# A change to a kernel

A Trainium2 kernel in Tile. Each change is traced through the code before it is run; then its result is given, and at the end why.

## The inputs

From the reference program:

~~~python
kernel_name = 'mk_xattn_ffn_d1_seqx_r2_272f84'
~~~

The reference program's inputs, by name, type and shape:

~~~text
x: float32 [2, 1024, 2048]
ctx_4096: float32 [2, 2048, 2048]
L0_xattn_x1_scale: float32 [1]
L0_xattn_x1_zp: float32 [1]
L0_xattn_x2_scale: float32 [1]
L0_xattn_x2_zp: float32 [1]
L0_ffn_W_base: float32 [2048, 2048]
L0_ffn_b_base: float32 [2048]
L0_ffn_W_router: float32 [8, 2048]
L0_ffn_lora_A: float32 [8, 16, 2048]
L0_ffn_lora_B: float32 [8, 2048, 16]
~~~

## The kernel

This version passes the check below.

~~~python
from contextlib import ExitStack
import concourse.bass as bass
import concourse.tile as tile
from concourse import bass_isa, mybir
from concourse._compat import with_exitstack
from concourse.masks import make_identity
F32 = mybir.dt.float32
F16 = mybir.dt.float16
I32 = mybir.dt.int32
U32 = mybir.dt.uint32
U8 = mybir.dt.uint8
AF = mybir.ActivationFunctionType
ALU = mybir.AluOpType
AX = mybir.AxisListType
PSUM = bass.MemoryType.PSUM
P = 128
NB = 2
T = 1024
D = 2048
O = 2048
E = 8
R = 16
KT = D // P
NT = T // P
C = 512
NC = O // C
ER = E * R
AR = ER + E
EPS = 1e-5
YS = 256.0
@with_exitstack
def xattn_ffn_kernel(ctx, tc, x, cx, scal, wT, bias, arT, bT, out):
    nc = tc.nc
    const = ctx.enter_context(tc.tile_pool(name="const", bufs=1))
    pool = ctx.enter_context(tc.tile_pool(name="pool", bufs=1))
    small = ctx.enter_context(tc.tile_pool(name="small", bufs=3))
    psum = ctx.enter_context(tc.tile_pool(name="psum", bufs=1, space=PSUM))
    def mm_psum(name):
        return psum.tile([P, C], F32, tag="mm", bufs=5, name=name)
    def st(shape, dt, name):
        return pool.tile(shape, dt, tag="st", bufs=5, name=name)
    sc = const.tile([P, 4], F32)
    nc.scalar.dma_start(sc, scal)
    z1 = sc[:, 1:2]
    z2 = sc[:, 3:4]
    rec = const.tile([P, 2], F32)
    nc.vector.reciprocal(rec[:, 0:1], sc[:, 0:1])
    nc.vector.reciprocal(rec[:, 1:2], sc[:, 2:3])
    r1 = rec[:, 0:1]
    r2 = rec[:, 1:2]
    s12 = const.tile([P, 1], F32)
    nc.vector.tensor_tensor(s12, sc[:, 0:1], sc[:, 2:3], ALU.mult)
    nz2 = const.tile([P, 1], F32)
    nc.vector.tensor_scalar(nz2, z2, -1.0, None, ALU.mult)
    magic = const.tile([P, 1], I32)
    nc.gpsimd.memset(magic, 0x5F3759DF)
    iota = const.tile([P, E], F32)
    for e in range(E):
        nc.gpsimd.memset(iota[:, e : e + 1], float(e))
    ident = const.tile([P, P], F16)
    make_identity(nc, ident)
    ones = const.tile([P, P], F32)
    nc.gpsimd.memset(ones, 1.0)
    def rstd_of(mv, name):
        hv = small.tile([P, 1], F32, tag="hv", name=f"hv_{name}")
        nc.vector.tensor_scalar(hv, mv[:, 1:2], EPS, -0.5, ALU.add, ALU.mult)
        v = small.tile([P, 1], F32, tag="v", name=f"v_{name}")
        nc.vector.tensor_scalar(v, mv[:, 1:2], EPS, None, ALU.add)
        h = small.tile([P, 1], I32, tag="ih", name=f"ih_{name}")
        nc.vector.tensor_scalar(h, v.bitcast(I32), 1, None, ALU.logical_shift_right)
        r = small.tile([P, 1], F32, tag="r", name=f"r_{name}")
        nc.vector.tensor_tensor(r.bitcast(I32), magic, h, ALU.subtract)
        t = small.tile([P, 1], F32, tag="t", name=f"t_{name}")
        for _ in range(4):
            nc.vector.tensor_scalar(t, r, r, hv, ALU.mult, ALU.mult)
            nc.vector.tensor_scalar(r, t, 1.5, r, ALU.add, ALU.mult)
        return r
    def stats_aggr(bst, name):
        mv = small.tile([P, 2], F32, tag="mv", name=f"mv_{name}")
        nc.vector.bn_aggr(mv, bst)
        return mv
    def load_x(b, i):
        xt = pool.tile([P, D], F32, tag="x", bufs=8, name=f"x_{b}_{i}")
        rows = x[b, i * P : (i + 1) * P, :]
        if b == 0 and i == 0:
            for c in range(NC):
                nc.sync.dma_start(
                    xt[:, c * C : (c + 1) * C], rows[:, c * C : (c + 1) * C]
                )
        else:
            nc.sync.dma_start(xt, rows)
        return xt
    def ln1(b, i, xt):
        n = f"{b}_{i}"
        bst = small.tile([P, NC, 6], F32, tag="bst", name=f"bst_{n}")
        for c in range(NC):
            nc.vector.bn_stats(bst[:, c], xt[:, c * C : (c + 1) * C])
        mv = stats_aggr(bst, n)
        r = rstd_of(mv, n)
        a = small.tile([P, 1], F32, tag="a", name=f"a_{n}")
        nc.vector.tensor_tensor(a, r, r1, ALU.mult)
        ma = small.tile([P, 1], F32, tag="ma", name=f"ma_{n}")
        nc.vector.tensor_tensor(ma, mv[:, 0:1], a, ALU.mult)
        cc = small.tile([P, 1], F32, tag="cc", name=f"cc_{n}")
        nc.vector.tensor_tensor(cc, z1, ma, ALU.subtract)
        q8 = pool.tile([P, D], U8, tag="q8", bufs=1, name=f"q8_{n}")
        nc.scalar.activation(q8, xt, AF.Identity, bias=cc, scale=a)
        qn = st([P, D], F16, f"qn_{n}")
        nc.vector.tensor_scalar(qn, q8, z1, None, ALU.subtract)
        at = pool.tile([P, KT, P], F16, tag="yt", bufs=17, name=f"at_{n}")
        nc.sync.dma_start_transpose(at, qn)
        return at
    def load_b(b, c):
        pieces = []
        for j in range(4):
            bp = pool.tile([P, 4, C], F16, tag="wt", bufs=10, name=f"b_{b}_{c}_{j}")
            for h in range(2):
                k0 = j * 4 + h * 2
                s = st([P, 2, C], F32, f"bs_{b}_{c}_{j}_{h}")
                nc.sync.dma_start(
                    s,
                    cx[b, k0 * P : (k0 + 2) * P, c * C : (c + 1) * C].rearrange(
                        "(k p) n -> p k n", p=P
                    ),
                )
                u = pool.tile([P, 2, C], U8, tag="u8", bufs=2, name=f"u_{b}_{c}_{j}_{h}")
                nc.vector.tensor_scalar(u, s, r2, z2, ALU.mult, ALU.add)
                nc.scalar.activation(
                    bp[:, h * 2 : h * 2 + 2, :], u, AF.Identity, bias=nz2
                )
            pieces.append(bp)
        return pieces
    def gemm1(b, i, c, xt, at, bp):
        ps = mm_psum(f"g1_{b}_{i}_{c}")
        for k in range(KT):
            nc.tensor.matmul(
                ps, at[:, k, :], bp[k // 4][:, k % 4, :], start=k == 0, stop=k == KT - 1
            )
        xs = xt[:, c * C : (c + 1) * C]
        nc.vector.scalar_tensor_tensor(xs, ps, s12, xs, ALU.mult, ALU.add)
    def pow2(dst, src):
        i = small.tile([P, 1], I32, tag="p2", name=f"p2_{pow2.n}")
        pow2.n += 1
        nc.vector.tensor_scalar(
            i, src.bitcast(I32), 24, 23, ALU.logical_shift_right, ALU.logical_shift_left
        )
        nc.vector.tensor_scalar(dst.bitcast(I32), i, float(64 << 23), None, ALU.add)
    pow2.n = 0
    ar = const.tile([P, KT, 2 * AR], F16)
    pA = const.tile([P, 1], F32)
    pR = const.tile([P, 1], F32)
    lB = const.tile([P, 1], F32)
    lfac = const.tile([P, 1], F32)
    def prep_lora():
        ps = psum.tile([P, C], F32, tag="mm", bufs=5, name="arn")
        def load_a(q, n):
            s = st([P, 4, AR], F32, f"a32_{n}_{q}")
            nc.sync.dma_start(
                s, arT[q * 4 * P : (q + 1) * 4 * P, :].rearrange("(k p) n -> p k n", p=P)
            )
            return s
        for q in range(4):
            s = load_a(q, 0)
            nc.scalar.activation(s, s, AF.Square)
            for k in range(4):
                nc.tensor.matmul(
                    ps[:, :AR],
                    ones,
                    s[:, k, :],
                    start=q + k == 0,
                    stop=q + k == 6,
                )
        m = small.tile([P, 2], F32, tag="mx", name="mxa")
        nc.vector.tensor_reduce(m[:, 0:1], ps[:, :ER], AX.X, ALU.max)
        nc.vector.tensor_reduce(m[:, 1:2], ps[:, ER:AR], AX.X, ALU.max)
        pow2(pA, m[:, 0:1])
        pow2(pR, m[:, 1:2])
        g = small.tile([P, 2], F32, tag="mx", name="ga")
        nc.vector.reciprocal(g[:, 0:1], pA)
        nc.vector.reciprocal(g[:, 1:2], pR)
        nc.vector.tensor_scalar(g, g, 2.0**13, None, ALU.mult)
        nc.vector.tensor_scalar(lfac, pR, 2.0**-13 / YS, None, ALU.mult)
        for q in range(4):
            s = load_a(q, 1)
            ks = slice(q * 4, q * 4 + 4)
            for j, (lo, hi) in enumerate(((0, ER), (ER, AR))):
                nc.scalar.activation(
                    ar[:, ks, lo:hi], s[:, :, lo:hi], AF.Copy, scale=g[:, j : j + 1]
                )
                nc.vector.scalar_tensor_tensor(
                    ar[:, ks, AR + lo : AR + hi],
                    s[:, :, lo:hi],
                    g[:, j : j + 1],
                    ar[:, ks, lo:hi],
                    ALU.mult,
                    ALU.subtract,
                )
    b_max = const.tile([P, 1], F32)
    def prep_bmax():
        m = small.tile([P, NC], F32, tag="bm", name="bm")
        for c in range(NC):
            s = st([P, C], F32, f"bms_{c}")
            nc.sync.dma_start(s, bT[:, c * C : (c + 1) * C])
            nc.vector.tensor_reduce(
                m[:, c : c + 1], s, AX.X, ALU.max, apply_absolute_value=True
            )
        m1 = small.tile([P, 1], F32, tag="bm1", name="bm1")
        nc.vector.tensor_reduce(m1, m, AX.X, ALU.max)
        nc.gpsimd.partition_all_reduce(b_max, m1, P, bass_isa.ReduceOp.max)
        i = small.tile([P, 1], I32, tag="p2", name="p2b")
        nc.vector.tensor_scalar(
            i, b_max.bitcast(I32), 0x7F800000, 1 << 23, ALU.bitwise_and, ALU.bitwise_or
        )
        pb = small.tile([P, 1], F32, tag="pb", name="pb")
        nc.vector.tensor_tensor(pb, i.bitcast(F32), pA, ALU.mult)
        nc.vector.reciprocal(lB, pb)
        nc.vector.tensor_scalar(lB, lB, 2.0**14, None, ALU.mult)
    gW = const.tile([P, NC], F32)
    uW = const.tile([P, NC], F32)
    sB = const.tile([P, NC], F32)
    def w_norm(c):
        acc = small.tile([P, 8], F32, tag="wacc", name=f"wacc_{c}")
        for j in range(8):
            s = st([P, 2, C], F32, f"wn_{c}_{j}")
            nc.sync.dma_start(
                s,
                wT[j * 2 * P : (j + 1) * 2 * P, c * C : (c + 1) * C].rearrange(
                    "(k p) n -> p k n", p=P
                ),
            )
            nc.scalar.activation(s, s, AF.Square, accum_out=acc[:, j : j + 1])
        a1 = small.tile([P, 1], F32, tag="wa1", name=f"wa1_{c}")
        nc.vector.tensor_reduce(a1, acc, AX.X, ALU.add)
        ps = mm_psum(f"wn_{c}")
        nc.tensor.matmul(ps[:, 0:1], ones, a1, start=True, stop=True)
        n2 = small.tile([P, 1], F32, tag="n2", name=f"n2_{c}")
        nc.vector.tensor_copy(n2, ps[:, 0:1])
        pw = small.tile([P, 1], F32, tag="pw", name=f"pw_{c}")
        pow2(pw, n2)
        g = gW[:, c : c + 1]
        nc.vector.reciprocal(g, pw)
        nc.vector.tensor_scalar(g, g, 2.0**13, lB, ALU.mult, ALU.min)
        u = uW[:, c : c + 1]
        nc.vector.reciprocal(u, g)
        nc.vector.tensor_scalar(u, u, 1.0 / YS, None, ALU.mult)
        nc.vector.tensor_tensor(sB[:, c : c + 1], g, pA, ALU.mult)
    def load_w(b, c):
        g = gW[:, c : c + 1]
        his, los = [], []
        for j in range(4):
            hi = pool.tile([P, 4, C], F16, tag="wt", bufs=10, name=f"wh_{b}_{c}_{j}")
            lo = pool.tile([P, 4, C], F16, tag="wt", bufs=10, name=f"wl_{b}_{c}_{j}")
            for h in range(2):
                k0 = j * 4 + h * 2
                s = st([P, 2, C], F32, f"ws_{b}_{c}_{j}_{h}")
                nc.sync.dma_start(
                    s,
                    wT[k0 * P : (k0 + 2) * P, c * C : (c + 1) * C].rearrange(
                        "(k p) n -> p k n", p=P
                    ),
                )
                hs = hi[:, h * 2 : h * 2 + 2, :]
                nc.scalar.activation(hs, s, AF.Copy, scale=g)
                nc.vector.scalar_tensor_tensor(
                    lo[:, h * 2 : h * 2 + 2, :], s, g, hs, ALU.mult, ALU.subtract
                )
            his.append(hi)
            los.append(lo)
        s = st([P, C], F32, f"lbs_{b}_{c}")
        nc.sync.dma_start(s, bT[:, c * C : (c + 1) * C])
        lb = pool.tile([P, 2, C], F16, tag="lb", bufs=2, name=f"lb_{b}_{c}")
        nc.scalar.activation(lb[:, 0], s, AF.Copy, scale=sB[:, c : c + 1])
        nc.vector.scalar_tensor_tensor(
            lb[:, 1], s, sB[:, c : c + 1], lb[:, 0], ALU.mult, ALU.subtract
        )
        bb = pool.tile([P, C], F32, tag="bb", bufs=1, name=f"bb_{b}_{c}")
        nc.sync.dma_start(
            bb,
            bias[c * C : (c + 1) * C].rearrange("(o c) -> o c", o=1).to_broadcast([P, C]),
        )
        return his, los, lb, bb
    def ln2(b, i, xt):
        n = f"2_{b}_{i}"
        bst = small.tile([P, NC, 6], F32, tag="bst", name=f"bst_{n}")
        for c in range(NC):
            nc.vector.bn_stats(bst[:, c], xt[:, c * C : (c + 1) * C])
        mv = stats_aggr(bst, n)
        r = rstd_of(mv, n)
        a = small.tile([P, 1], F32, tag="a", name=f"a_{n}")
        nc.vector.tensor_scalar(a, r, YS, None, ALU.mult)
        hn = st([P, D], F16, f"hn_{n}")
        ln = st([P, D], F16, f"ln_{n}")
        for h in range(2):
            hs = slice(h * (D // 2), (h + 1) * (D // 2))
            y = st([P, D // 2], F32, f"y_{n}_{h}")
            nc.vector.tensor_scalar(y, xt[:, hs], mv[:, 0:1], a, ALU.subtract, ALU.mult)
            nc.scalar.activation(hn[:, hs], y, AF.Copy)
            nc.vector.tensor_tensor(ln[:, hs], y, hn[:, hs], ALU.subtract)
        yh = pool.tile([P, KT, P], F16, tag="yt", bufs=17, name=f"yh_{n}")
        nc.sync.dma_start_transpose(yh, hn)
        yl = pool.tile([P, KT, P], F16, tag="yt", bufs=17, name=f"yl_{n}")
        nc.sync.dma_start_transpose(yl, ln)
        return yh, yl
    def router(b, i, yh, yl):
        n = f"{b}_{i}"
        ph = psum.tile([P, C], F32, tag="h", bufs=2, name=f"ph_{n}")
        for k in range(KT):
            nc.tensor.matmul(
                ph[:, : 2 * AR], yh[:, k, :], ar[:, k, :], start=k == 0, stop=False
            )
        for k in range(KT):
            nc.tensor.matmul(
                ph[:, AR : 2 * AR],
                yl[:, k, :],
                ar[:, k, :AR],
                start=False,
                stop=k == KT - 1,
            )
        lo = pool.tile([P, AR], F32, tag="hlo", bufs=1, name=f"hlo_{n}")
        nc.scalar.activation(lo, ph[:, AR : 2 * AR], AF.Copy)
        hf = pool.tile([P, AR], F32, tag="hf", bufs=2, name=f"hf_{n}")
        nc.vector.tensor_tensor(hf, ph[:, :AR], lo, ALU.add)
        lg = small.tile([P, E], F32, tag="lg", name=f"lg_{n}")
        nc.vector.tensor_scalar(lg, hf[:, ER:AR], lfac, None, ALU.mult)
        mx = small.tile([P, 1], F32, tag="mxl", name=f"mx_{n}")
        nc.vector.tensor_reduce(mx, lg, AX.X, ALU.max, negate=True)
        ex = small.tile([P, E], F32, tag="ex", name=f"ex_{n}")
        ss = small.tile([P, 1], F32, tag="ss", name=f"ss_{n}")
        nc.scalar.activation(ex, lg, AF.Exp, bias=mx, accum_out=ss)
        rs = small.tile([P, 1], F32, tag="rs", name=f"rs_{n}")
        nc.vector.reciprocal(rs, ss)
        pr = small.tile([P, E], F32, tag="pr", name=f"pr_{n}")
        nc.vector.tensor_scalar(pr, ex, rs, None, ALU.mult)
        m8 = small.tile([P, 8], F32, tag="m8", name=f"m8_{n}")
        nc.vector.max(m8, pr)
        i8 = small.tile([P, 8], U32, tag="i8", name=f"i8_{n}")
        nc.vector.max_index(i8, m8, pr)
        fi = small.tile([P, 2], F32, tag="fi", name=f"fi_{n}")
        nc.vector.tensor_copy(fi, i8[:, 0:2])
        dn = small.tile([P, 1], F32, tag="dn", name=f"dn_{n}")
        nc.vector.tensor_tensor(dn, m8[:, 0:1], m8[:, 1:2], ALU.add)
        nc.vector.reciprocal(dn, dn)
        w2 = small.tile([P, 2], F32, tag="w2", name=f"w2_{n}")
        nc.vector.tensor_scalar(w2, m8[:, 0:2], dn, 2.0**-12, ALU.mult, ALU.mult)
        wa = small.tile([P, 2, E], F32, tag="wa", name=f"wa_{n}")
        for j in range(2):
            nc.vector.tensor_scalar(
                wa[:, j], iota, fi[:, j : j + 1], w2[:, j : j + 1], ALU.is_equal, ALU.mult
            )
        we = small.tile([P, E], F32, tag="we", name=f"we_{n}")
        nc.vector.tensor_tensor(we, wa[:, 0], wa[:, 1], ALU.add)
        hw = pool.tile([P, ER], F32, tag="hw", bufs=1, name=f"hw_{n}")
        nc.vector.tensor_tensor(
            hw.rearrange("p (e r) -> p e r", e=E),
            hf[:, :ER].rearrange("p (e r) -> p e r", e=E),
            we.unsqueeze(2).to_broadcast([P, E, R]),
            ALU.mult,
        )
        hh = pool.tile([P, 2, ER], F16, tag="hh", bufs=2, name=f"hh_{n}")
        nc.scalar.activation(hh[:, 0], hw, AF.Copy)
        nc.vector.tensor_tensor(hh[:, 1], hw, hh[:, 0], ALU.subtract)
        pt = psum.tile([P, 2, P], F16, tag="tr", bufs=1, name=f"pt_{n}")
        for j in range(2):
            nc.tensor.transpose(pt[:, j], hh[:, j], ident)
        hT = pool.tile([P, 2, P], F16, tag="hT", bufs=NT, name=f"hT_{n}")
        nc.scalar.activation(hT, pt, AF.Copy)
        return hT
    def gemm2(b, i, c, xt, yh, yl, hT, w):
        his, los, lb, bb = w
        xs = xt[:, c * C : (c + 1) * C]
        nc.vector.tensor_tensor(xs, xs, bb, ALU.add)
        ps = mm_psum(f"g2_{b}_{i}_{c}")
        n = 0
        for a, wt in ((yl, his), (yh, los), (yh, his)):
            for k in range(KT):
                nc.tensor.matmul(
                    ps, a[:, k, :], wt[k // 4][:, k % 4, :], start=n == 0, stop=False
                )
                n += 1
        for j, (p, q) in enumerate(((1, 0), (0, 1), (0, 0))):
            nc.tensor.matmul(ps, hT[:, p], lb[:, q], start=False, stop=j == 2)
        nc.vector.scalar_tensor_tensor(xs, ps, uW[:, c : c + 1], xs, ALU.mult, ALU.add)
        nc.scalar.dma_start(
            out[b, i * P : (i + 1) * P, c * C : (c + 1) * C], xs
        )
    for b in range(NB):
        xt, at = [None] * NT, [None] * NT
        bp = [None] * NC
        def tok(i):
            xt[i] = load_x(b, i)
            at[i] = ln1(b, i, xt[i])
        tok(0)
        bp[0] = load_b(b, 0)
        for i in range(1, NT):
            tok(i)
        for c in range(NC):
            if c:
                bp[c] = load_b(b, c)
            for i in range(NT):
                gemm1(b, i, c, xt[i], at[i], bp[c])
        if b == 0:
            prep_lora()
            prep_bmax()
            w_norm(0)
        w = load_w(b, 0)
        yt = [ln2(b, i, xt[i]) for i in range(NT)]
        hT = [None] * NT
        for c in range(NC):
            for i in range(NT):
                if c == 0:
                    hT[i] = router(b, i, *yt[i])
                gemm2(b, i, c, xt[i], *yt[i], hT[i], w)
            if c + 1 < NC:
                if b == 0:
                    w_norm(c + 1)
                w = load_w(b, c + 1)
_OUTS = [((NB, T, O), "float32")]
def kernel(**inputs):
    import numpy as np
    import concourse.bacc as bacc
    from concourse.bass_utils import run_bass_kernel_spmd
    f = {k: np.asarray(v) for k, v in inputs.items()}
    scal = np.concatenate(
        [
            f["L0_xattn_x1_scale"].reshape(1),
            f["L0_xattn_x1_zp"].reshape(1),
            f["L0_xattn_x2_scale"].reshape(1),
            f["L0_xattn_x2_zp"].reshape(1),
        ]
    )
    arrays = {
        "x": f["x"],
        "cx": f["ctx_4096"],
        "scal": np.broadcast_to(scal, (P, 4)),
        "wT": f["L0_ffn_W_base"].T,
        "bias": f["L0_ffn_b_base"],
        "arT": np.concatenate(
            [f["L0_ffn_lora_A"].reshape(ER, D), f["L0_ffn_W_router"]], axis=0
        ).T,
        "bT": f["L0_ffn_lora_B"].transpose(0, 2, 1).reshape(ER, O),
    }
    nc = bacc.Bacc("TRN2", target_bir_lowering=False, num_devices=1, dynamic_dma_scratch_size=1024)
    feed, args = {}, []
    for name, a in arrays.items():
        a = np.ascontiguousarray(a)
        feed[f"in_{name}_dram"] = a
        args.append(
            nc.dram_tensor(
                f"in_{name}_dram", a.shape, mybir.dt.from_np(a.dtype), kind="ExternalInput"
            ).ap()
        )
    for i, (shape, dtype) in enumerate(_OUTS):
        args.append(
            nc.dram_tensor(
                f"out_{i}_dram", shape, mybir.dt.from_np(np.dtype(dtype)), kind="ExternalOutput"
            ).ap()
        )
    with tile.TileContext(nc) as tc:
        xattn_ffn_kernel(tc, *args)
    r = run_bass_kernel_spmd(nc, [feed], core_ids=[0])
    return r.results[0]["out_0_dram"]
~~~

## The check

Each version is built for the chip and then run in the instruction-level simulator with its race detector on. The run must end, and the outputs must be finite and agree with the reference within bounds. A version can fail by a data race, a semaphore race, a deadlock, NaN or inf, wrong values, a read of memory that it has not written, or a refusal by the build. The simulator fills memory that was never written with NaN and refuses most reads of bytes that still belong to an earlier tile. Tile gives a tile its slot at its first write; tiles of one tag take their slots in the order in which the code first writes them, while other ready work may be reordered; a deadlock over slots is found when the kernel is built. The race detector takes semaphore waits and drains, with what follows from them, as order. Queue order serves between TensorE's matmuls and transposes, except in the row-tile case below; on another engine it does not order a compute instruction's write after an earlier compute instruction's read, whatever the distance. It also counts as data races, when nothing orders them, two engines on one PSUM bank and 32-partition quadrant, reads included; two matmuls from different row tiles of one tiling mode into one bank and quadrant; and two Pool instructions in which different Q7 cores both read or both write the same 16 partitions, the cores being counted from each operand's start partition. A wait on an engine's compute instruction covers its earlier compute instructions. Most reads of SBUF or PSUM bytes last written under another tensor's name are refused, padding included.

## Change 1, to the kernel above

~~~diff
--- before.py
+++ after.py
@@ -3,7 +3,6 @@
 import concourse.tile as tile
 from concourse import bass_isa, mybir
 from concourse._compat import with_exitstack
-from concourse.masks import make_identity
 F32 = mybir.dt.float32
 F16 = mybir.dt.float16
 I32 = mybir.dt.int32
@@ -26,8 +25,12 @@
 NC = O // C
 ER = E * R
 AR = ER + E
+HD = D // 2
+HK = KT // 2
+NP = NT // 2
 EPS = 1e-5
 YS = 256.0
+U_BUFS = 36
 @with_exitstack
 def xattn_ffn_kernel(ctx, tc, x, cx, scal, wT, bias, arT, bT, out):
     nc = tc.nc
@@ -35,10 +38,13 @@
     pool = ctx.enter_context(tc.tile_pool(name="pool", bufs=1))
     small = ctx.enter_context(tc.tile_pool(name="small", bufs=3))
     psum = ctx.enter_context(tc.tile_pool(name="psum", bufs=1, space=PSUM))
+    dram = ctx.enter_context(tc.tile_pool(name="dram", bufs=1, space=bass.MemoryType.DRAM))
     def mm_psum(name):
-        return psum.tile([P, C], F32, tag="mm", bufs=5, name=name)
+        return psum.tile([P, C], F32, tag="mm", bufs=8, name=name)
+    def u_tile(shape, dt, name):
+        return pool.tile(shape, dt, tag="u", bufs=U_BUFS, name=name)
     def st(shape, dt, name):
-        return pool.tile(shape, dt, tag="st", bufs=5, name=name)
+        return pool.tile(shape, dt, tag="st", bufs=4, name=name)
     sc = const.tile([P, 4], F32)
     nc.scalar.dma_start(sc, scal)
     z1 = sc[:, 1:2]
@@ -57,8 +63,6 @@
     iota = const.tile([P, E], F32)
     for e in range(E):
         nc.gpsimd.memset(iota[:, e : e + 1], float(e))
-    ident = const.tile([P, P], F16)
-    make_identity(nc, ident)
     ones = const.tile([P, P], F32)
     nc.gpsimd.memset(ones, 1.0)
     def rstd_of(mv, name):
@@ -80,21 +84,25 @@
         nc.vector.bn_aggr(mv, bst)
         return mv
     def load_x(b, i):
-        xt = pool.tile([P, D], F32, tag="x", bufs=8, name=f"x_{b}_{i}")
-        rows = x[b, i * P : (i + 1) * P, :]
-        if b == 0 and i == 0:
-            for c in range(NC):
-                nc.sync.dma_start(
-                    xt[:, c * C : (c + 1) * C], rows[:, c * C : (c + 1) * C]
-                )
-        else:
-            nc.sync.dma_start(xt, rows)
+        xt = []
+        for h in range(2):
+            t = u_tile([P, HD], F32, f"x_{b}_{i}_{h}")
+            src = x[b, i * P : (i + 1) * P, h * HD : (h + 1) * HD]
+            if b == 0 and i == 0:
+                for c in range(2):
+                    cs = slice(c * C, (c + 1) * C)
+                    nc.sync.dma_start(t[:, cs], src[:, cs])
+            else:
+                nc.sync.dma_start(t, src)
+            xt.append(t)
         return xt
+    def xs_of(xt, c):
+        return xt[c // 2][:, (c % 2) * C : (c % 2 + 1) * C]
     def ln1(b, i, xt):
         n = f"{b}_{i}"
         bst = small.tile([P, NC, 6], F32, tag="bst", name=f"bst_{n}")
         for c in range(NC):
-            nc.vector.bn_stats(bst[:, c], xt[:, c * C : (c + 1) * C])
+            nc.vector.bn_stats(bst[:, c], xs_of(xt, c))
         mv = stats_aggr(bst, n)
         r = rstd_of(mv, n)
         a = small.tile([P, 1], F32, tag="a", name=f"a_{n}")
@@ -103,17 +111,19 @@
         nc.vector.tensor_tensor(ma, mv[:, 0:1], a, ALU.mult)
         cc = small.tile([P, 1], F32, tag="cc", name=f"cc_{n}")
         nc.vector.tensor_tensor(cc, z1, ma, ALU.subtract)
-        q8 = pool.tile([P, D], U8, tag="q8", bufs=1, name=f"q8_{n}")
-        nc.scalar.activation(q8, xt, AF.Identity, bias=cc, scale=a)
+        at = u_tile([P, KT, P], F16, f"at_{n}")
         qn = st([P, D], F16, f"qn_{n}")
-        nc.vector.tensor_scalar(qn, q8, z1, None, ALU.subtract)
-        at = pool.tile([P, KT, P], F16, tag="yt", bufs=17, name=f"at_{n}")
+        for h in range(2):
+            hs = slice(h * HD, (h + 1) * HD)
+            q8 = pool.tile([P, HD], U8, tag="q8", bufs=2, name=f"q8_{n}_{h}")
+            nc.scalar.activation(q8, xt[h], AF.Identity, bias=cc, scale=a)
+            nc.vector.tensor_scalar(qn[:, hs], q8, z1, None, ALU.subtract)
         nc.sync.dma_start_transpose(at, qn)
         return at
     def load_b(b, c):
         pieces = []
         for j in range(4):
-            bp = pool.tile([P, 4, C], F16, tag="wt", bufs=10, name=f"b_{b}_{c}_{j}")
+            bp = u_tile([P, 4, C], F16, f"b_{b}_{c}_{j}")
             for h in range(2):
                 k0 = j * 4 + h * 2
                 s = st([P, 2, C], F32, f"bs_{b}_{c}_{j}_{h}")
@@ -123,7 +133,7 @@
                         "(k p) n -> p k n", p=P
                     ),
                 )
-                u = pool.tile([P, 2, C], U8, tag="u8", bufs=2, name=f"u_{b}_{c}_{j}_{h}")
+                u = pool.tile([P, 2, C], U8, tag="q8", bufs=2, name=f"u_{b}_{c}_{j}_{h}")
                 nc.vector.tensor_scalar(u, s, r2, z2, ALU.mult, ALU.add)
                 nc.scalar.activation(
                     bp[:, h * 2 : h * 2 + 2, :], u, AF.Identity, bias=nz2
@@ -136,7 +146,7 @@
             nc.tensor.matmul(
                 ps, at[:, k, :], bp[k // 4][:, k % 4, :], start=k == 0, stop=k == KT - 1
             )
-        xs = xt[:, c * C : (c + 1) * C]
+        xs = xs_of(xt, c)
         nc.vector.scalar_tensor_tensor(xs, ps, s12, xs, ALU.mult, ALU.add)
     def pow2(dst, src):
         i = small.tile([P, 1], I32, tag="p2", name=f"p2_{pow2.n}")
@@ -152,7 +162,7 @@
     lB = const.tile([P, 1], F32)
     lfac = const.tile([P, 1], F32)
     def prep_lora():
-        ps = psum.tile([P, C], F32, tag="mm", bufs=5, name="arn")
+        ps = mm_psum("arn")
         def load_a(q, n):
             s = st([P, 4, AR], F32, f"a32_{n}_{q}")
             nc.sync.dma_start(
@@ -215,106 +225,154 @@
         nc.vector.tensor_tensor(pb, i.bitcast(F32), pA, ALU.mult)
         nc.vector.reciprocal(lB, pb)
         nc.vector.tensor_scalar(lB, lB, 2.0**14, None, ALU.mult)
-    gW = const.tile([P, NC], F32)
-    uW = const.tile([P, NC], F32)
-    sB = const.tile([P, NC], F32)
-    def w_norm(c):
-        acc = small.tile([P, 8], F32, tag="wacc", name=f"wacc_{c}")
-        for j in range(8):
-            s = st([P, 2, C], F32, f"wn_{c}_{j}")
-            nc.sync.dma_start(
-                s,
-                wT[j * 2 * P : (j + 1) * 2 * P, c * C : (c + 1) * C].rearrange(
-                    "(k p) n -> p k n", p=P
-                ),
-            )
-            nc.scalar.activation(s, s, AF.Square, accum_out=acc[:, j : j + 1])
-        a1 = small.tile([P, 1], F32, tag="wa1", name=f"wa1_{c}")
+    gW = const.tile([P, 2], F32)
+    uW = const.tile([P, 2], F32)
+    sB = const.tile([P, 2], F32)
+    def load_wrow(k, cp, n):
+        s = st([P, HD], F32, n)
+        nc.sync.dma_start(s, wT[k * P : (k + 1) * P, cp * HD : (cp + 1) * HD])
+        return s
+    def w_norm(cp):
+        acc = small.tile([P, KT], F32, tag="wacc", name=f"wacc_{cp}")
+        for k in range(KT):
+            s = load_wrow(k, cp, f"wn_{cp}_{k}")
+            nc.scalar.activation(s, s, AF.Square, accum_out=acc[:, k : k + 1])
+        a1 = small.tile([P, 1], F32, tag="wa1", name=f"wa1_{cp}")
         nc.vector.tensor_reduce(a1, acc, AX.X, ALU.add)
-        ps = mm_psum(f"wn_{c}")
-        nc.tensor.matmul(ps[:, 0:1], ones, a1, start=True, stop=True)
-        n2 = small.tile([P, 1], F32, tag="n2", name=f"n2_{c}")
-        nc.vector.tensor_copy(n2, ps[:, 0:1])
-        pw = small.tile([P, 1], F32, tag="pw", name=f"pw_{c}")
+        n2 = small.tile([P, 1], F32, tag="n2", name=f"n2_{cp}")
+        nc.gpsimd.partition_all_reduce(n2, a1, P, bass_isa.ReduceOp.add)
+        pw = small.tile([P, 1], F32, tag="pw", name=f"pw_{cp}")
         pow2(pw, n2)
-        g = gW[:, c : c + 1]
+        g = gW[:, cp : cp + 1]
         nc.vector.reciprocal(g, pw)
         nc.vector.tensor_scalar(g, g, 2.0**13, lB, ALU.mult, ALU.min)
-        u = uW[:, c : c + 1]
+        u = uW[:, cp : cp + 1]
         nc.vector.reciprocal(u, g)
         nc.vector.tensor_scalar(u, u, 1.0 / YS, None, ALU.mult)
-        nc.vector.tensor_tensor(sB[:, c : c + 1], g, pA, ALU.mult)
-    def load_w(b, c):
-        g = gW[:, c : c + 1]
-        his, los = [], []
-        for j in range(4):
-            hi = pool.tile([P, 4, C], F16, tag="wt", bufs=10, name=f"wh_{b}_{c}_{j}")
-            lo = pool.tile([P, 4, C], F16, tag="wt", bufs=10, name=f"wl_{b}_{c}_{j}")
-            for h in range(2):
-                k0 = j * 4 + h * 2
-                s = st([P, 2, C], F32, f"ws_{b}_{c}_{j}_{h}")
-                nc.sync.dma_start(
-                    s,
-                    wT[k0 * P : (k0 + 2) * P, c * C : (c + 1) * C].rearrange(
-                        "(k p) n -> p k n", p=P
-                    ),
-                )
-                hs = hi[:, h * 2 : h * 2 + 2, :]
-                nc.scalar.activation(hs, s, AF.Copy, scale=g)
-                nc.vector.scalar_tensor_tensor(
-                    lo[:, h * 2 : h * 2 + 2, :], s, g, hs, ALU.mult, ALU.subtract
-                )
-            his.append(hi)
-            los.append(lo)
-        s = st([P, C], F32, f"lbs_{b}_{c}")
-        nc.sync.dma_start(s, bT[:, c * C : (c + 1) * C])
-        lb = pool.tile([P, 2, C], F16, tag="lb", bufs=2, name=f"lb_{b}_{c}")
-        nc.scalar.activation(lb[:, 0], s, AF.Copy, scale=sB[:, c : c + 1])
+        nc.vector.tensor_scalar(sB[:, cp : cp + 1], g, pA, 2.0, ALU.mult, ALU.mult)
+    def split_w(src, cp, n):
+        m = src.shape[-1]
+        w = pool.tile([P, 2, 2 * C], F16, tag="w", bufs=4, name=n)
+        g = gW[:, cp : cp + 1]
+        nc.scalar.activation(w[:, 0, :m], src, AF.Copy, scale=g)
         nc.vector.scalar_tensor_tensor(
-            lb[:, 1], s, sB[:, c : c + 1], lb[:, 0], ALU.mult, ALU.subtract
-        )
-        bb = pool.tile([P, C], F32, tag="bb", bufs=1, name=f"bb_{b}_{c}")
-        nc.sync.dma_start(
-            bb,
-            bias[c * C : (c + 1) * C].rearrange("(o c) -> o c", o=1).to_broadcast([P, C]),
-        )
-        return his, los, lb, bb
+            w[:, 1, :m], src, g, w[:, 0, :m], ALU.mult, ALU.subtract
+        )
+        return w
+    def w_step(b, cp, grp, k):
+        n = f"{b}_{cp}_{grp}_{k}"
+        if grp == 3:
+            s = st([P, C], F32, f"ws_{n}")
+            nc.sync.dma_start(
+                s, wT[(HK + k) * P : (HK + k + 1) * P, cp * HD : cp * HD + C]
+            )
+            return split_w(s, cp, f"w_{n}")
+        top = load_wrow(k, cp, f"wt_{n}")
+        b11, b12 = top[:, :C], top[:, C:]
+        if grp == 0:
+            nc.vector.tensor_tensor(b12, b12, b11, ALU.subtract)
+            return split_w(top, cp, f"w_{n}")
+        if grp == 1:
+            nc.vector.tensor_tensor(b11, b11, b12, ALU.subtract)
+            nc.sync.dma_start(
+                b12, wT[(HK + k) * P : (HK + k + 1) * P, cp * HD + C : (cp + 1) * HD]
+            )
+            nc.vector.tensor_tensor(b11, b11, b12, ALU.add)
+            return split_w(top, cp, f"w_{n}")
+        bot = load_wrow(HK + k, cp, f"wb_{n}")
+        nc.vector.tensor_tensor(bot, bot, top, ALU.subtract)
+        nc.vector.tensor_tensor(bot[:, :C], bot[:, :C], bot[:, C:], ALU.subtract)
+        return split_w(bot, cp, f"w_{n}")
+    def load_lb(b, cp):
+        s = st([P, HD], F32, f"lbs_{b}_{cp}")
+        nc.sync.dma_start(s, bT[:, cp * HD : (cp + 1) * HD])
+        lb = pool.tile([P, 3, 2, C], F16, tag="lb", bufs=1, name=f"lb_{b}_{cp}")
+        g = sB[:, cp : cp + 1]
+        def split(j, src):
+            nc.scalar.activation(lb[:, j, 0], src, AF.Copy, scale=g)
+            nc.vector.scalar_tensor_tensor(
+                lb[:, j, 1], src, g, lb[:, j, 0], ALU.mult, ALU.subtract
+            )
+        split(0, s[:, :C])
+        split(1, s[:, C:])
+        nc.vector.tensor_tensor(s[:, :C], s[:, :C], s[:, C:], ALU.subtract)
+        split(2, s[:, :C])
+        return lb
+    def add_bias(b, cp, xc):
+        for c in range(2):
+            bb = pool.tile([P, C], F32, tag="bb", bufs=1, name=f"bb_{b}_{cp}_{c}")
+            o0 = cp * HD + c * C
+            nc.sync.dma_start(
+                bb,
+                bias[o0 : o0 + C].rearrange("(o c) -> o c", o=1).to_broadcast([P, C]),
+            )
+            for i in range(NT):
+                xs = xc[i][:, c * C : (c + 1) * C]
+                nc.vector.tensor_tensor(xs, xs, bb, ALU.add)
     def ln2(b, i, xt):
         n = f"2_{b}_{i}"
-        bst = small.tile([P, NC, 6], F32, tag="bst", name=f"bst_{n}")
+        bst = small.tile([P, NC, 6], F32, tag="bst2", bufs=NT, name=f"bst_{n}")
         for c in range(NC):
-            nc.vector.bn_stats(bst[:, c], xt[:, c * C : (c + 1) * C])
+            nc.vector.bn_stats(bst[:, c], xs_of(xt, c))
         mv = stats_aggr(bst, n)
         r = rstd_of(mv, n)
-        a = small.tile([P, 1], F32, tag="a", name=f"a_{n}")
+        am = small.tile([P, 2], F32, tag="am", bufs=4, name=f"am_{n}")
+        a = am[:, 0:1]
         nc.vector.tensor_scalar(a, r, YS, None, ALU.mult)
-        hn = st([P, D], F16, f"hn_{n}")
-        ln = st([P, D], F16, f"ln_{n}")
-        for h in range(2):
-            hs = slice(h * (D // 2), (h + 1) * (D // 2))
-            y = st([P, D // 2], F32, f"y_{n}_{h}")
-            nc.vector.tensor_scalar(y, xt[:, hs], mv[:, 0:1], a, ALU.subtract, ALU.mult)
-            nc.scalar.activation(hn[:, hs], y, AF.Copy)
-            nc.vector.tensor_tensor(ln[:, hs], y, hn[:, hs], ALU.subtract)
-        yh = pool.tile([P, KT, P], F16, tag="yt", bufs=17, name=f"yh_{n}")
-        nc.sync.dma_start_transpose(yh, hn)
-        yl = pool.tile([P, KT, P], F16, tag="yt", bufs=17, name=f"yl_{n}")
-        nc.sync.dma_start_transpose(yl, ln)
-        return yh, yl
-    def router(b, i, yh, yl):
+        nc.vector.tensor_scalar(am[:, 1:2], mv[:, 0:1], a, -1.0, ALU.mult, ALU.mult)
+        return am
+    def y_prep(b, p, x0, x1, am0, am1):
+        ops = {}
+        for o in ("a11", "a21", "s3", "a22", "s1", "s2", "a12", "s4"):
+            ops[o] = u_tile([P, 2, 2, HK // 2, P], F16, f"y_{o}_{b}_{p}")
+        def emit(o, q, t):
+            nat = pool.tile([P, 2, C], F16, tag="nat", bufs=2, name=f"nat_{o}_{b}_{p}_{q}")
+            nc.scalar.activation(nat[:, 0], t, AF.Copy)
+            nc.vector.tensor_tensor(nat[:, 1], t, nat[:, 0], ALU.subtract)
+            nc.sync.dma_start_transpose(
+                ops[o][:, q].rearrange("p h k t -> p (h k) t"),
+                nat.rearrange("p h c -> p (h c)"),
+            )
+        for q in range(2):
+            qs = slice(q * C, (q + 1) * C)
+            def norm(o, xh, am):
+                t = pool.tile([P, C], F32, tag="yt", bufs=3, name=f"yt_{o}_{b}_{p}_{q}")
+                nc.scalar.activation(
+                    t, xh[:, qs], AF.Identity, scale=am[:, 0:1], bias=am[:, 1:2]
+                )
+                return t
+            t1 = norm("a11", x0[0], am0)
+            emit("a11", q, t1)
+            t2 = norm("a21", x1[0], am1)
+            emit("a21", q, t2)
+            t3 = pool.tile([P, C], F32, tag="yt", bufs=3, name=f"yt_s3_{b}_{p}_{q}")
+            nc.vector.tensor_tensor(t3, t1, t2, ALU.subtract)
+            emit("s3", q, t3)
+            t4 = norm("a22", x1[1], am1)
+            emit("a22", q, t4)
+            nc.vector.tensor_tensor(t2, t2, t4, ALU.add)
+            emit("s1", q, t2)
+            nc.vector.tensor_tensor(t1, t2, t1, ALU.subtract)
+            emit("s2", q, t1)
+            t5 = norm("a12", x0[1], am0)
+            emit("a12", q, t5)
+            nc.vector.tensor_tensor(t5, t5, t1, ALU.subtract)
+            emit("s4", q, t5)
+        return ops
+    def ysl(y, hl, k):
+        return y[:, k // 4, hl, k % 4, :]
+    def router(b, i, ya, yb):
         n = f"{b}_{i}"
-        ph = psum.tile([P, C], F32, tag="h", bufs=2, name=f"ph_{n}")
+        ph = mm_psum(f"ph_{n}")
+        def yk(hl, k):
+            return ysl(ya if k < HK else yb, hl, k % HK)
         for k in range(KT):
             nc.tensor.matmul(
-                ph[:, : 2 * AR], yh[:, k, :], ar[:, k, :], start=k == 0, stop=False
+                ph[:, : 2 * AR], yk(0, k), ar[:, k, :], start=k == 0, stop=False
             )
         for k in range(KT):
             nc.tensor.matmul(
-                ph[:, AR : 2 * AR],
-                yl[:, k, :],
-                ar[:, k, :AR],
-                start=False,
-                stop=k == KT - 1,
+                ph[:, AR : 2 * AR], yk(1, k), ar[:, k, :AR], start=False, stop=k == KT - 1
             )
         lo = pool.tile([P, AR], F32, tag="hlo", bufs=1, name=f"hlo_{n}")
         nc.scalar.activation(lo, ph[:, AR : 2 * AR], AF.Copy)
@@ -341,7 +399,7 @@
         nc.vector.tensor_tensor(dn, m8[:, 0:1], m8[:, 1:2], ALU.add)
         nc.vector.reciprocal(dn, dn)
         w2 = small.tile([P, 2], F32, tag="w2", name=f"w2_{n}")
-        nc.vector.tensor_scalar(w2, m8[:, 0:2], dn, 2.0**-12, ALU.mult, ALU.mult)
+        nc.vector.tensor_scalar(w2, m8[:, 0:2], dn, 2.0**-13, ALU.mult, ALU.mult)
         wa = small.tile([P, 2, E], F32, tag="wa", name=f"wa_{n}")
         for j in range(2):
             nc.vector.tensor_scalar(
@@ -359,29 +417,91 @@
         hh = pool.tile([P, 2, ER], F16, tag="hh", bufs=2, name=f"hh_{n}")
         nc.scalar.activation(hh[:, 0], hw, AF.Copy)
         nc.vector.tensor_tensor(hh[:, 1], hw, hh[:, 0], ALU.subtract)
-        pt = psum.tile([P, 2, P], F16, tag="tr", bufs=1, name=f"pt_{n}")
-        for j in range(2):
-            nc.tensor.transpose(pt[:, j], hh[:, j], ident)
         hT = pool.tile([P, 2, P], F16, tag="hT", bufs=NT, name=f"hT_{n}")
-        nc.scalar.activation(hT, pt, AF.Copy)
+        nc.sync.dma_start_transpose(hT, hh.rearrange("p h c -> p (h c)"))
         return hT
-    def gemm2(b, i, c, xt, yh, yl, hT, w):
-        his, los, lb, bb = w
-        xs = xt[:, c * C : (c + 1) * C]
-        nc.vector.tensor_tensor(xs, xs, bb, ALU.add)
-        ps = mm_psum(f"g2_{b}_{i}_{c}")
-        n = 0
-        for a, wt in ((yl, his), (yh, los), (yh, his)):
-            for k in range(KT):
+    GROUPS = (
+        (("a11", 0), ("s1", 1)),
+        (("s2", 0), ("s4", 1)),
+        (("a22", 0), ("s3", 1)),
+        (("a12", 0),),
+    )
+    def evac(xs, ps, cp):
+        nc.vector.scalar_tensor_tensor(xs, ps, uW[:, cp : cp + 1], xs, ALU.mult, ALU.add)
+    def lora_mm(ps, hT, lb, j, stop):
+        for i, (p, q) in enumerate(((1, 0), (0, 1), (0, 0))):
+            nc.tensor.matmul(
+                ps, hT[:, p], lb[:, j, q], start=False, stop=stop and i == 2,
+                skip_group_check=True,
+            )
+    def phase2(b, cp, xc, ys, hT):
+        lb = load_lb(b, cp)
+        add_bias(b, cp, xc)
+        bx = [None] * NP
+        by = [None] * NP
+        def c11(p):
+            return xc[2 * p][:, :C]
+        def c12(p):
+            return xc[2 * p][:, C:]
+        def c21(p):
+            return xc[2 * p + 1][:, :C]
+        def c22(p):
+            return xc[2 * p + 1][:, C:]
+        def mm(ps, y, w, j, k, first, last):
+            for i, (a, q) in enumerate(((1, 0), (0, 1), (0, 0))):
                 nc.tensor.matmul(
-                    ps, a[:, k, :], wt[k // 4][:, k % 4, :], start=n == 0, stop=False
-                )
-                n += 1
-        for j, (p, q) in enumerate(((1, 0), (0, 1), (0, 0))):
-            nc.tensor.matmul(ps, hT[:, p], lb[:, q], start=False, stop=j == 2)
-        nc.vector.scalar_tensor_tensor(xs, ps, uW[:, c : c + 1], xs, ALU.mult, ALU.add)
+                    ps,
+                    ysl(y, a, k),
+                    w[:, q, j * C : (j + 1) * C],
+                    start=first and i == 0,
+                    stop=last and i == 2,
+                    skip_group_check=True,
+                )
+        for grp in range(4):
+            for k in range(HK):
+                w = w_step(b, cp, grp, k)
+                for p in range(NP):
+                    y = ys[p]
+                    first, last = k == 0, k == HK - 1
+                    if grp == 0:
+                        if first:
+                            bx[p] = mm_psum(f"x_{b}_{cp}_{p}")
+                            by[p] = mm_psum(f"y_{b}_{cp}_{p}")
+                        mm(bx[p], y["a11"], w, 0, k, first, last)
+                        mm(by[p], y["s1"], w, 1, k, first, last)
+                        if last:
+                            evac(c11(p), bx[p], cp)
+                            evac(c22(p), by[p], cp)
+                    elif grp == 1:
+                        mm(bx[p], y["s2"], w, 0, k, False, last)
+                        mm(by[p], y["s4"], w, 1, k, False, False)
+                        if last:
+                            lora_mm(by[p], hT[2 * p], lb, 1, True)
+                            evac(c12(p), bx[p], cp)
+                            evac(c12(p), by[p], cp)
+                    elif grp == 2:
+                        if first:
+                            by[p] = mm_psum(f"z_{b}_{cp}_{p}")
+                        mm(by[p], y["a22"], w, 0, k, first, False)
+                        mm(bx[p], y["s3"], w, 1, k, False, False)
+                        if last:
+                            lora_mm(by[p], hT[2 * p + 1], lb, 2, True)
+                            lora_mm(bx[p], hT[2 * p + 1], lb, 1, True)
+                            evac(c21(p), by[p], cp)
+                            evac(c21(p), bx[p], cp)
+                            evac(c22(p), bx[p], cp)
+                            put(b, cp, 2 * p + 1, xc)
+                    else:
+                        if first:
+                            bx[p] = mm_psum(f"v_{b}_{cp}_{p}")
+                        mm(bx[p], y["a12"], w, 0, k, first, False)
+                        if last:
+                            lora_mm(bx[p], hT[2 * p], lb, 0, True)
+                            evac(c11(p), bx[p], cp)
+                            put(b, cp, 2 * p, xc)
+    def put(b, cp, i, xc):
         nc.scalar.dma_start(
-            out[b, i * P : (i + 1) * P, c * C : (c + 1) * C], xs
+            out[b, i * P : (i + 1) * P, cp * HD : (cp + 1) * HD], xc[i]
         )
     for b in range(NB):
         xt, at = [None] * NT, [None] * NT
@@ -393,27 +513,45 @@
         bp[0] = load_b(b, 0)
         for i in range(1, NT):
             tok(i)
-        for c in range(NC):
+        for c in range(2):
             if c:
                 bp[c] = load_b(b, c)
             for i in range(NT):
+                gemm1(b, i, c, xt[i], at[i], bp[c])
+        for c in range(2, NC):
+            bp[c] = load_b(b, c)
+        for i in range(NT):
+            for c in range(2, NC):
                 gemm1(b, i, c, xt[i], at[i], bp[c])
         if b == 0:
             prep_lora()
             prep_bmax()
             w_norm(0)
-        w = load_w(b, 0)
-        yt = [ln2(b, i, xt[i]) for i in range(NT)]
-        hT = [None] * NT
-        for c in range(NC):
-            for i in range(NT):
-                if c == 0:
-                    hT[i] = router(b, i, *yt[i])
-                gemm2(b, i, c, xt[i], *yt[i], hT[i], w)
-            if c + 1 < NC:
-                if b == 0:
-                    w_norm(c + 1)
-                w = load_w(b, c + 1)
+        ys, am = [], [None] * NT
+        spill = []
+        for p in range(NP):
+            for i in (2 * p, 2 * p + 1):
+                am[i] = ln2(b, i, xt[i])
+            i = 2 * p
+            ys.append(y_prep(b, p, xt[i], xt[i + 1], am[i], am[i + 1]))
+            for i in (2 * p, 2 * p + 1):
+                d = dram.tile([P, HD], F32, name=f"spill_{b}_{i}")
+                nc.scalar.dma_start(d, xt[i][1])
+                spill.append(d)
+        hT = []
+        for p in range(NP):
+            y = ys[p]
+            hT.append(router(b, 2 * p, y["a11"], y["a12"]))
+            hT.append(router(b, 2 * p + 1, y["a21"], y["a22"]))
+        phase2(b, 0, [xt[i][0] for i in range(NT)], ys, hT)
+        if b == 0:
+            w_norm(1)
+        xc = []
+        for i in range(NT):
+            t = u_tile([P, HD], F32, f"xr_{b}_{i}")
+            nc.sync.dma_start(t, spill[i])
+            xc.append(t)
+        phase2(b, 1, xc, ys, hT)
 _OUTS = [((NB, T, O), "float32")]
 def kernel(**inputs):
     import numpy as np
~~~

### Trace

1. The hunks, in order.
- The `make_identity` import and `ident` go. `HD=1024`, `HK=8`, `NP=4`, `U_BUFS=36` arrive.
- A DRAM pool `dram` is added. `mm` goes from 5 to 8 banks, tags `h` and `tr` go, and `st` goes from 5 to 4.
- A shared tag `u` (36 slots) replaces `x`, `wt` and the old `yt`. It holds x halves, `at`, `bp` and the eight `y_*` operands per pair.
- `ln1` quantises by halves, and `q8` now has bufs=2, shared with the former `u8`.
- `w_norm` works per column half, uses `partition_all_reduce` add, and `gW/uW/sB` become [P,2].
- `load_w` becomes `split_w`/`w_step` with tag `w` bufs=4. `load_lb` (bufs=1) and `add_bias` are new.
- `ln2` returns `am`. `y_prep` is new, with tags `nat` (2) and a new `yt` (3).
- `router` takes its banks from `mm`, and a DMA transpose makes `hT`.
- `phase2` with `GROUPS` replaces `gemm2`.
- The main loop reorders gemm1, spills the upper x halves to DRAM and reloads them before `phase2(b, 1, ...)`.

2. SBUF bytes per partition. u 36*4096=147456, st 16384, q8 2048, w 16384, lb 6144, bb 2048, nat 4096, yt 6144, hlo/hf/hw/hh/hT 7264: 207968. Const, with `ar` at 8704 and `ones` at 512, is about 9664. Small is about 4352. The total is about 221984. The partition has 229376, less the 1024 named by `dynamic_dma_scratch_size=1024`. The old pools come to about 227400 by the same sum, so space closes.

3. PSUM. `mm` takes 8 banks of 2 KiB ([P,512] F32), which is the whole 16 KiB the Trainium skill gives a partition. No other PSUM tag is left. In `phase2` grp 0, `bx` and `by` for four pairs take exactly 8. The z tiles in grp 2 wait for the evacuation of by[p] at the end of grp 1, and that evacuation needs no z bank. This closes.

4. Shapes and operands. `ops[o][:, q]` is [P,2,4,128], rearranged to [P,8,128], and receives the transpose of a [P,1024] F16 `nat`. `ysl(y, hl, k)` indexes q=k//4, hl, k%4, which matches. `hT` [P,2,128] takes `hh` [P,256]. The transposes are 2-byte, write SBUF, and go from `nc.sync`, as the Trainium skill requires of a DMA transpose. `put` is defined after `phase2` but before any call. No trace error is found.

5. Tag `u` during gemm1. Per batch there are 16 x halves and 8 `at`, 24 live. `load_b` for c=0, 1 and 2 adds 12, reaching 36. `load_b(b,3)` waits for the c=0 pieces, whose readers `gemm1(b,i,0,...)` need nothing later. This closes.

6. Tag `u` during `y_prep`, first count. `for o in ("a11", "a21", "s3", "a22", "s1", "s2", "a12", "s4")` makes 8 tiles of 2*2*4*128*2=4096 bytes. Over `NP=4` pairs that is 32, beside 8 lower x halves `xt[i][0]`, which phase2 accumulates into: 40 against 36. Does something release early? `GROUPS` and `phase2` read a11, s1, s2, s4, a22, s3 and a12, but never a21. The router for token tile 2p+1 is the last reader of a21, so 28+8=36 can stand once the routers are done. The figure 40 is therefore too pessimistic, and the transient must be traced.

7. The pairs by hand, b=0, with all `at` and `bp` released.
- p=0: 16 x + 8 y = 24. After the readers and spills of xt[0][1] and xt[1][1], 22.
- p=1: 30, then 28.
- p=2: 36, then 34. This just fits even if no router has run.
- p=3: 34 live. The routers of pairs 0 to 2 come later in the code but depend only on their own pairs, so they may run early. They release three a21 tiles: 31 live, made of 8 lower x halves, xt[6][1], xt[7][1] and 21 operands.

Five slots are left, and pair 3 first-writes eight tiles within q=0.

8. Which slots can come free while pair 3 writes? In q=0 the tiles are first written in the order a11, a21, s3, a22, s1: five slots, 36 live. `emit("s2", q, t1)` needs a sixth. The candidates are:
- xt[7][1]: its readers include `t4 = norm("a22", x1[1], am1)` at q=1.
- xt[6][1]: its readers include `t5 = norm("a12", x0[1], am0)` at q=1.
- a21 of pair 3: its reader is router 7, which reads k=4..7, the q=1 half of the operand.
- Lower x halves: released only after the `phase2(b, 0, ...)` stores.
- The other operands of pairs 0 to 2: all read again in `phase2(b, 1, ...)`.

Every near candidate depends on q=1 of pair 3.

9. Can q=1 overtake q=0? `nat` has 2 slots. nat_s2 at q=0 is held by its transpose, which waits for the `u` slot of s2. nat_a12 at q=0 takes the second slot, and its transpose waits for a `u` slot after s2. nat_s4 at q=0 then has none, and every nat tile of q=1 comes after it in that tag's order. In `yt` (3 slots), t5 of q=0 stays live because `emit("s4", q, t5)` cannot write its nat tile. t1 and t2 of q=1 can take the other two slots, t3 of q=1 cannot start, and t4 and t5 of q=1 come after it. So the norms that would free the upper x halves never run. The cycle closes: s2 slot, upper x half or a21, q=1, nat slot, s2 transpose.

10. Could `phase2` free lower halves before pair 3 is built? Each `w` tile is read by all four pairs in `for p in range(NP)`, including `y["a11"]` of pair 3. With 4 `w` slots the k loop stops at k=3. Even the first store, in grp 2, is out of reach. The cycle stands on any schedule.

11. Remaining places. `d = dram.tile([P, HD], F32, name=...)` sits in a bufs=1 pool with no `tag`. If the tag falls to the variable name `d`, the spills share it; whether the second would then wait for the reload of the first, a further deadlock, is left open. If the tag follows `name`, it closes. The printed lines do not settle it. In `w_step` grp 1, the DMA into `b12` follows the subtract that reads it, and Tile tracks that dependency. The factors are consistent: `sB` gains 2.0 and `w2` goes to 2.0**-13.

12. Order of faults. The data chains, spaces and shapes show nothing earlier. The slot cycle over tag `u` in `y_prep` of pair 3 needs 31+8=39 slots against 36 and holds whatever ready work is moved forward. It is certain and is found when the kernel is built. The DRAM tag, if it matters at all, could only add another deadlock. The forecast is a deadlock over slots.

Verdict before the run: it deadlocks (chance of passing: 5 in 100).

### Result

The version deadlocked.

~~~text
DeadlockException: Deadlock detected!
Tile w_0_0_0_4_2702 (needed by I-2703, InstActivation from kernel.py::257) is waiting for a slot of tag 'w' of pool 'pool' (bufs=4); all of that tag's slots are held by w_0_0_0_0_2574, w_0_0_0_1_2612, w_0_0_0_2_2642, w_0_0_0_3_2672.
Tile wt_0_0_1_0_2827 (needed by I-2828, InstDMACopy from kernel.py::233) is waiting for a slot of tag 'st' of pool 'pool' (bufs=4); all of that tag's slots are held by wt_0_0_0_4_2699, wt_0_0_0_5_2729, wt_0_0_0_6_2759, wt_0_0_0_7_2789.
Tile x_0_0_3_2601 (needed by I-2603, InstMatmult from kernel.py::452) is waiting for a slot of tag 'mm' of pool 'psum' (bufs=8); all of that tag's slots are held by ph_0_6_2399, ph_0_7_2470, x_0_0_0_2577, x_0_0_1_2585, x_0_0_2_2593, y_0_0_0_2578, y_0_0_1_2586, y_0_0_2_2594.
Tile y_s2_0_3_1876 (needed by I-1912, InstDmaTransposeAnt from kernel.py::332) is waiting for a slot of tag 'u' of pool 'pool' (bufs=36); all of that tag's slots are held by x_0_0_0_100, x_0_1_0_189, x_0_2_0_232, x_0_3_0_275, x_0_4_0_318, x_0_5_0_361, x_0_6_0_404, x_0_6_1_406, x_0_7_0_447, x_0_7_1_449, y_a11_0_0_1403, y_a11_0_1_1559, y_a11_0_2_1715, y_a11_0_3_1871, y_a12_0_0_1409, y_a12_0_1_1565, y_a12_0_2_1721, y_a21_0_3_1872, y_a22_0_0_1406, y_a22_0_1_1562, y_a22_0_2_1718, y_a22_0_3_1874, y_s1_0_0_1407, y_s1_0_1_1563, y_s1_0_2_1719, y_s1_0_3_1875, y_s2_0_0_1408, y_s2_0_1_1564, y_s2_0_2_1720, [cut]
Tile nat_s4_0_3_0_1920 (needed by I-1921, InstActivation from kernel.py::330) is waiting for a slot of tag 'nat' of pool 'pool' (bufs=2); all of that tag's slots are held by nat_a12_0_3_0_1915, nat_s2_0_3_0_1909.
Tile yt_s3_0_3_1_1936 (needed by I-1937, InstTensorTensor from kernel.py::349) is waiting for a slot of tag 'yt' of pool 'pool' (bufs=3); all of that tag's slots are held by yt_a11_0_3_1_1924, yt_a12_0_3_0_1913, yt_a21_0_3_1_1930.
[cut]
~~~

## Trying a fix

Steps 7 to 9 hold: y_s2_0_3 finds tag 'u' (bufs=36) full, with x_0_6_1 and x_0_7_1 among its holders, while nat_s4_0_3_0 and yt_s3_0_3_1 wait behind it. A repair has to free both upper halves before pair 3's q=1 norms; the existing spill can do that through 'st'.

~~~diff
--- before.py
+++ after.py
@@ -533,10 +533,12 @@
             for i in (2 * p, 2 * p + 1):
                 am[i] = ln2(b, i, xt[i])
-            i = 2 * p
-            ys.append(y_prep(b, p, xt[i], xt[i + 1], am[i], am[i + 1]))
-            for i in (2 * p, 2 * p + 1):
                 d = dram.tile([P, HD], F32, name=f"spill_{b}_{i}")
                 nc.scalar.dma_start(d, xt[i][1])
                 spill.append(d)
+                t = st([P, HD], F32, f"xu_{b}_{i}")
+                nc.sync.dma_start(t, d)
+                xt[i] = [xt[i][0], t]
+            i = 2 * p
+            ys.append(y_prep(b, p, xt[i], xt[i + 1], am[i], am[i + 1]))
         hT = []
         for p in range(NP):
~~~

Upper halves leave 'u' after ln2 and the spill. At pair 3, 8 lower halves, 21 operands and 7 new ones make 36. y_s4 waits for a21, which router 7 releases: nat_s4 holds one 'nat' slot and the other carries q=1. The copies take two 'st' slots per pair, ahead of the w_step tiles, and add no space. The main risk is that tight eighth operand; wrong values or a race in the never-run phase2 could also show. Chance of passing: 77 in 100.

The patched version passed the check.

The pass confirms that the cycle over tag `u` is gone and that `phase2` gives correct values; the patched version was not run on a chip. The patch cures the fault and gives up direct reads: both upper halves of a pair now make a DRAM round trip before `y_prep` and hold two of four `st` slots. "A repair has to free both upper halves" is too strong: more `u` slots, with room taken elsewhere, could also do.

## Why change 1 failed

The rule, from the code and the message: a slot's release must not depend on work that cannot run until its waiter has that slot. Before the change, `x` had its own 8 slots, and `yt` had 17 for the `at` tiles and the 16 operand tiles of a batch, so an operand never needed a slot that an x tile held.

On a chip. The build stops while the instructions are being ordered, so no program exists and nothing reaches a chip.

The trace in hindsight. The trace's forecast was right, and steps 7 to 9 decided it.

Step 12 is false in "needs 31+8=39 slots against 36": with the upper halves still in `u`, 38 suffice by the code. Then s4 alone waits in one `nat` slot, q=1 goes through the other, and the a22 norm's read of the upper half frees a slot. In the patched version the upper halves are outside `u`, so 29 live tiles and seven operands fill 36, and s4 can wait for pair 3's a21 in the same way.

Step 10 reaches the right end by a wrong reason: the four `w` slots do not by themselves stop the loop at k=3, since at k=0 to 3 pair 3 reads only the q=0 halves of a11 and s1, which had their slots. There the `w` tiles stayed held because `x_0_0_3` had no bank while `ph_0_6` and `ph_0_7` held two; with banks free the loop would still stop within grp 0, at the q=1 halves.

Step 11 left open whether `dram.tile` would deadlock by its tag. The patched version moves those lines but keeps the pool and the names, and passes, so they do not stop it.

To carry over. When several operands are moved to one shared tag, count the live slots at each producer group and follow whether any reader of the tile that must free the next slot depends on the waiter, directly or through the slots held behind it. Include the small staging tags (`nat`, `yt`) in that walk, since they fix how far later work can run ahead.
